# A change to a kernel

A Trainium2 kernel in raw Bass. Each change is traced through the code before it is run; then its result is given, and at the end why.

## The reference

~~~python
import numpy as np
import jax
import jax.numpy as jnp
def _softmax(x, axis=-1):
    return jax.nn.softmax(x, axis=axis)
def _gelu(x):
    return jax.nn.gelu(x, approximate=True)
def _silu(x):
    return jax.nn.silu(x)
def _sigmoid(x):
    return jax.nn.sigmoid(x)
def _layernorm(x, axis=-1, eps=1e-05):
    m = jnp.mean(x, axis=axis, keepdims=True)
    v = jnp.var(x, axis=axis, keepdims=True)
    return (x - m) / jnp.sqrt(v + eps)
def _scatter_add(tgt, idx, src, axis=0):
    return tgt.at[idx].add(src)
def _segment_sum(src, seg, n):
    return jax.ops.segment_sum(src, seg, n)
kernel_name = 'mk_adj_resnorm_d1_adj_r2_bf0363'
def setup_inputs(seed: int=0):
    np.random.seed(seed)
    _w = jnp.asarray
    def _rec_inputs():
        import jax
        import jax.numpy as jnp
        _gk = jax.random.key(seed)
        x = -0.000929 + 1 * jax.random.normal(jax.random.fold_in(_gk, 1), (8192, 128), jnp.float32)
        _a = jax.random.bernoulli(jax.random.fold_in(_gk, 2), 0.000244141, (8192, 8192))
        adj = _a.astype(jnp.int32)
        return (x, adj)
    x, adj = _rec_inputs()
    def _L0_gnn_setup():
        import jax, jax.numpy as jnp
        import numpy as np
        N = 4096
        D_IN = 128
        D_OUT = 128
        ALPHA = 0.2
        NEG = -9000000000000000.0
        key = jax.random.key(seed)
        k1, k2, k3, k4 = jax.random.split(key, 4)
        input = jax.random.normal(k1, (N, D_IN), dtype=jnp.float32)
        adj = jax.random.randint(k2, (N, N), 0, 2, dtype=jnp.int32)
        lim_w = 1.414 * np.sqrt(6.0 / (D_IN + D_OUT))
        W = jax.random.uniform(k3, (D_IN, D_OUT), jnp.float32, -lim_w, lim_w)
        lim_a = 1.414 * np.sqrt(6.0 / (2 * D_OUT + 1))
        a = jax.random.uniform(k4, (2 * D_OUT, 1), jnp.float32, -lim_a, lim_a)
        return {'input': input, 'adj': adj, 'W': W, 'a': a}
    _L0_gnn_all = _L0_gnn_setup()
    _L0_gnn_in = {k: v for k, v in _L0_gnn_all.items() if k in ('W', 'a')}
    del _L0_gnn_all
    return {'x': x, 'adj': adj, 'L0_gnn_W': _L0_gnn_in['W'], 'L0_gnn_a': _L0_gnn_in['a']}
def reference(x, adj, L0_gnn_W, L0_gnn_a):
    import jax
    import jax.numpy as jnp
    def _L0_gnn_ref(input, adj, W, a):
        import jax, jax.numpy as jnp
        import numpy as np
        N = 4096
        D_IN = 128
        D_OUT = 128
        ALPHA = 0.2
        NEG = -9000000000000000.0
        h = input @ W
        a1 = a[:D_OUT, 0]
        a2 = a[D_OUT:, 0]
        e = (h @ a1)[:, None] + (h @ a2)[None, :]
        e = jnp.where(e > 0, e, ALPHA * e)
        e = jnp.where(adj > 0, e, NEG)
        attention = jax.nn.softmax(e, axis=1)
        h_prime = attention @ h
        return jax.nn.elu(h_prime)
    x = _layernorm(x + _L0_gnn_ref(x, adj, L0_gnn_W, L0_gnn_a), axis=-1)
    return x
_drawn_inputs = setup_inputs
def setup_inputs(seed=0):
    import zlib
    import numpy as np
    out = dict(_drawn_inputs(seed))
    spreads = {}
    factors = {}
    for name, (base, spread) in spreads.items():
        noise = np.random.default_rng([zlib.crc32(name.encode()), seed]).standard_normal(out[name].shape)
        drawn = base * np.exp(spread * noise) if base else spread * noise
        out[name] = jnp.asarray(drawn.astype(out[name].dtype))
    for name, factor in factors.items():
        out[name] = (out[name] * factor).astype(out[name].dtype)
    return out
~~~

## The kernel

This version passes the check below. Parts that the changes do not touch are left out, as marked.

~~~python
from contextlib import ExitStack
import concourse.bass as bass
from concourse import mybir
SLOTS = 10
CHUNKS = 3
NEG = -9000000000000000.0
ALPHA = 0.2
EPS = 1e-5
class Steps:
    def __init__(self, eng, sem):
        self.eng, self.sem, self.n = eng, sem, 0
    def after(self, instruction):
        self.n += 1
        instruction.then_inc(self.sem, 1)
        self.eng.wait_ge(self.sem, self.n)
def hold(eng, sem, value, spare):
    eng.wait_ge(sem, value)
    eng.sem_inc(spare, 1)
def graph_attention(nc, x, adj, W, a, out):
    fp32, i32, u32, bf16 = mybir.dt.float32, mybir.dt.int32, mybir.dt.uint32, mybir.dt.bfloat16
    ACT, ALU, AX = mybir.ActivationFunctionType, mybir.AluOpType, mybir.AxisListType
    N, D = x.shape
    P = 128
    assert D == P and adj.shape[0] == N and adj.shape[1] == N
    TILES = N // P
    EDGES = CHUNKS * P
    HALF = N // 2
# ... lines 28 to 30 left out
    PAIR = 2
    GROUPS = 2
    BODY = PAIR * GROUPS
    BODIES = TILES // BODY
    HALVES = 2 * BODY
    LOAD_SLOTS = 4
    SQUARES = 4
    CAND = 2 * 8 * BITS
    PC = PAIR * CHUNKS
    ROW_COL, START_COL = SLOTS, SLOTS + 1
    SENT = SLOTS + 2
# ... lines 42 to 44 left out
    with ExitStack() as stack:
        sb = lambda name, shape, dt: stack.enter_context(nc.sbuf_tensor(name, shape, dt))
        ps = lambda name, shape, dt: stack.enter_context(nc.psum_tensor(name, shape, dt))
        sem = lambda name: stack.enter_context(nc.semaphore(name))
        x_sb = sb("x_sb", [P, TILES, D], fp32)
        adj_sb = sb("adj_sb", [P, LOAD_SLOTS, HALF], i32)
        square = sb("square", [P, SQUARES, HALF], bf16)
        ident = sb("ident", [P, P], fp32)
# ... lines 53 to 57 left out
        before = sb("before", [P, P], fp32)
        edge_iota = sb("edge_iota", [P, EDGES], i32)
        edge_id = sb("edge_id", [P, PC], i32)
        row_iota = sb("row_iota", [P, P], i32)
        slot_iota = sb("slot_iota", [P, SLOTS], i32)
        ones = sb("ones", [P, P], fp32)
        W_sb = sb("W_sb", [P, D], fp32)
        WT_sb = sb("WT_sb", [P, D], fp32)
        a_sb = sb("a_sb", [P, 2], fp32)
        a_bc = sb("a_bc", [P, 2, P], fp32)
# ... lines 68 to 74 stand in the diff
        top_int = sb("top_int", [P, 2 * PAIR, 8], i32)
        bit_set = sb("bit_set", [P, PAIR, CAND], i32)
        code_all = sb("code_all", [P, PAIR, CAND], fp32)
        cand = sb("cand", [P, PAIR, CAND], fp32)
        cand_rest = sb("cand_rest", [P, PAIR, CAND], fp32)
        code = sb("code", [P, PAIR, 16], fp32)
        is_code = sb("is_code", [P, PAIR, SLOTS], fp32)
        found = sb("found", [P, PAIR], fp32)
# ... lines 83 to 88 stand in the diff
        empty = sb("empty", [P, GROUPS, PAIR], fp32)
        sent = sb("sent", [P, PAIR, SENT], fp32)
        row_edge = sb("row_edge", [P, GROUPS, PAIR, EDGES], fp32)
        edge_in = sb("edge_in", [P, PC, SENT], fp32)
        slot_of = sb("slot_of", [P, PC], fp32)
        at_slot = sb("at_slot", [P, GROUPS, PC, SLOTS], fp32)
        own_code = sb("own_code", [P, PC, SLOTS], fp32)
        edge_code = sb("edge_code", [P, PC], fp32)
# ... lines 97 to 104 stand in the diff
        score = sb("score", [P, PAIR, SLOTS], fp32)
        score_l = sb("score_l", [P, PAIR, SLOTS], fp32)
        score_e = sb("score_e", [P, PAIR, SLOTS], fp32)
        weight = sb("weight", [P, PAIR, SLOTS], fp32)
        share = sb("share", [P, PAIR, SLOTS], fp32)
        row_max = sb("row_max", [P, PAIR], fp32)
        w_sum = sb("w_sum", [P, PAIR], fp32)
        w_inv = sb("w_inv", [P, PAIR], fp32)
        own_share = sb("own_share", [P, PC, SLOTS], fp32)
# ... lines 114 to 121 stand in the diff
        stats = sb("stats", [P, PAIR, 6], fp32)
        mean_var = sb("mean_var", [P, PAIR, 2], fp32)
# ... lines 124 to 129 stand in the diff
        n_bad_f = sb("n_bad_f", [P, 1], fp32)
        n_bad = sb("n_bad", [1, 1], i32)
        key = sb("key", [P, TILES], fp32)
# ... lines 133 to 159 left out
        r_y = sb("r_y", [1, D], fp32)
        r_out = sb("r_out", [1, D], fp32)
        fold = ps("fold", [P, LOAD_SLOTS, FOLD], fp32)
        small = ps("small", [P, 512], fp32)
        x_att_ps = ps("x_att_ps", [P, PAIR, 256], fp32)
        h_ps = ps("h_ps", [P, PAIR, 256], fp32)
        misc = ps("misc", [P, 512], fp32)
        starts_ps = small[:, 0:PAIR]
        edge_in_ps = small[:, 64:64 + PC * SENT].rearrange("p (c k) -> p c k", k=SENT)
        t_row_ps = small[:, 192:192 + PAIR * SLOTS].rearrange("p (t k) -> p t k", k=SLOTS)
        share_ps = small[:, 256:256 + PC * SLOTS].rearrange("p (c k) -> p c k", k=SLOTS)
        x_loaded = [sem(f"x_loaded{q}") for q in range(4)]
        weights_loaded = sem("weights_loaded")
        loaded = [sem(f"loaded{s}") for s in range(LOAD_SLOTS)]
        gathered = [sem(f"gathered{g}") for g in range(GROUPS)]
        out_stored = [sem(f"out_stored{g}") for g in range(GROUPS)]
        iotas_ready = sem("iotas_ready")
        v_const = sem("v_const")
        consts_ready = sem("consts_ready")
        w_turned = sem("w_turned")
        wt_ready = sem("wt_ready")
# ... lines 181 to 187 stand in the diff
        listed = sem("listed")
        v_step = sem("v_step")
        starts_made = sem("starts_made")
# ... lines 191 to 196 stand in the diff
        weighed = sem("weighed")
        shared = sem("shared")
        share_sent = sem("share_sent")
        spread_ready = sem("spread_ready")
# ... lines 201 to 209 stand in the diff
        v_rows = sem("v_rows")
        v_row = sem("v_row")
        row_to_pe = sem("row_to_pe")
# ... lines 213 to 219 left out
        sp_spare, pool_spare, act_spare, pe_spare, dve_spare = [
            sem(f"{e}_spare") for e in ("sp", "pool", "act", "pe", "dve")]
        def stage(i, g, k):
            j, place = i - (k - g + 1) // GROUPS, (g - k) % GROUPS
            return None if isinstance(j, int) and not 0 <= j < BODIES else (j, place)
# ... lines 225 to 231 left out
        first = lambda j: isinstance(j, int) and j == 0
        count = lambda j, g: j * GROUPS + (g + 1)
        with nc.Block() as block:
            @block.sync
            def _(sp):
                nc.sync.dma_start(W_sb[:], W).then_inc(weights_loaded, 16)
                with nc.allow_non_contiguous_dma(reason="256 numbers, one per partition"):
                    nc.sync.dma_start(a_sb[:, 0:1], a[D:2 * D, :]).then_inc(weights_loaded, 16)
                    nc.sync.dma_start(a_sb[:, 1:2], a[0:D, :]).then_inc(weights_loaded, 16)
                Q = TILES // 4
                for q in range(4):
                    nc.sync.dma_start(x_sb[:, q * Q:(q + 1) * Q, :],
                                      x_tiles[:, q * Q:(q + 1) * Q, :]).then_inc(x_loaded[q], 16)
# ... lines 245 to 254 left out
                for g in range(GROUPS):
                    sp.wait_ge(out_stored[g], 16 * BODIES)
                sp.wait_ge(n_bad_ready, 1)
                n = sp.value_load(n_bad[0:1, 0:1], min_val=0, max_val=N)
                with sp.If(n > 0):
                    with sp.Fori(0, n) as r:
# ... lines 261 to 264 left out
                        nc.sync.dma_start(x_row[:], x[bass.ds(row, 1), :]).then_inc(row_loaded, 16)
                        hold(sp, row_done, r + 1, sp_spare)
                        nc.sync.dma_start(out[bass.ds(row, 1), :], r_out[:]).then_inc(row_stored, 16)
                        hold(sp, row_stored, (r + 1) * 16, sp_spare)
            @block.gpsimd
            def _(pool):
                nc.gpsimd.iota(offset[:], pattern=[[1, P]], base=0, channel_multiplier=-1).then_inc(iotas_ready, 1)
                nc.gpsimd.iota(code_base[:].rearrange("p t h s b -> p (t h) s b"),
                               pattern=[[0, PAIR], [-HALF, 2], [0, 8], [-FOLD, BITS]], base=N,
                               channel_multiplier=0).then_inc(iotas_ready, 1)
                nc.gpsimd.iota(row_id[:], pattern=[[P, TILES]], base=1, channel_multiplier=1).then_inc(iotas_ready, 1)
                nc.gpsimd.iota(edge_iota[:], pattern=[[1, EDGES]], base=0, channel_multiplier=0).then_inc(iotas_ready, 1)
                nc.gpsimd.iota(edge_id[:].rearrange("p (t c) -> p t c", c=CHUNKS), pattern=[[0, PAIR], [P, CHUNKS]],
                               base=0, channel_multiplier=1).then_inc(iotas_ready, 1)
# ... lines 279 to 284 stand in the diff
                            hold(pool, summed, count(j, g) - GROUPS, pool_spare)
                        for c in range(PC):
                            nc.gpsimd.indirect_dma_start(
                                out=nb[:, g, c, :], out_offset=None, in_=x[:, :],
                                in_offset=bass.IndirectOffsetOnAxis(ap=index[:, g, c:c + 1], axis=0),
# ... lines 290 to 297 stand in the diff
                act.wait_ge(w_turned, 1)
                nc.scalar.copy(WT_sb[:], misc[:, 0:P]).then_inc(wt_ready, 1)
                def square_half(i, g, q):
                    h = g * 2 * PAIR + q
                    act.wait_ge(loaded[h % LOAD_SLOTS], i * (16 * HALVES // LOAD_SLOTS)
# ... lines 303 to 308 stand in the diff
                                         accum_out=half_sum[:, h:h + 1]).then_inc(squared, 1)
                def exp_weights(j, g):
# ... lines 311 to 328 stand in the diff
                        if p3:
# ... lines 330 to 337 stand in the diff
                with act.If(n > 0):
                    with act.Fori(0, n) as r:
                        hold(act, row_to_act, r * 2 + 1, act_spare)
                        nc.scalar.activation(r_w[:], r_e[:], ACT.Exp, bias=r_negmax_bc[:, 0:1],
                                             accum_out=r_wsum[:]).then_inc(act_to_row, 1)
                        hold(act, row_to_act, r * 2 + 2, act_spare)
                        nc.scalar.activation(r_zexp[:], r_zneg[:], ACT.Exp).then_inc(act_to_row, 1)
            @block.tensor
            def _(pe):
                pe.wait_ge(weights_loaded, 48)
                pe.wait_ge(consts_ready, 1)
                nc.tensor.transpose(misc[:, 0:P], W_sb[:], ident[:]).then_inc(w_turned, 1)
                pe.wait_ge(wt_ready, 1)
                for k in range(2):
                    last = nc.tensor.matmul(misc[:, P + k * D:P + (k + 1) * D], a_bc[:, k, :], WT_sb[:],
                                            start=True, stop=True)
                last.then_inc(wa_made, 1)
                for t in range(TILES):
                    if t % (TILES // 4) == 0:
                        pe.wait_ge(x_loaded[t // (TILES // 4)], 16)
                    last = nc.tensor.matmul(x_att_ps[:, 0, 0:1], x_sb[:, t, :], ones[:, 0:1],
# ... lines 359 to 366 stand in the diff
                    if not (first(i) and h < LOAD_SLOTS):
                        pe.wait_ge(picked, i * HALVES + (h + 1 - LOAD_SLOTS))
                    for b in range(BITS):
                        last = nc.tensor.matmul(fold[:, h % LOAD_SLOTS, :], bit_ident[:, b, :],
                                                square[:, h % SQUARES, b * FOLD:(b + 1) * FOLD],
                                                start=b == 0, stop=b == BITS - 1)
                    last.then_inc(folded, 1)
                def chunk_of(g, c):
                    return row_edge[:, g, c // CHUNKS, (c % CHUNKS) * P:(c % CHUNKS + 1) * P]
                def count_starts(j, g):
                    pe.wait_ge(listed, count(j, g))
                    nc.tensor.matmul(starts_ps, before[:], found[:], start=True, stop=True).then_inc(starts_made, 1)
                def fill_edges(j, g):
                    pe.wait_ge(routed, count(j, g))
                    for c in range(PC):
                        last = nc.tensor.matmul(edge_in_ps[:, c, :], chunk_of(g, c), sent[:, c // CHUNKS, :],
                                                start=True, stop=True)
                    last.then_inc(edges_filled, 1)
                def send_scores(j, g):
                    pe.wait_ge(t_ready, count(j, g))
                    for t in range(PAIR):
                        for c in range(CHUNKS):
                            last = nc.tensor.matmul(t_row_ps[:, t, :], edge_row[:, g, t * CHUNKS + c, :],
                                                    t_slot[:, t * CHUNKS + c, :],
                                                    start=c == 0, stop=c == CHUNKS - 1)
                    last.then_inc(t_sent, 1)
                def send_shares(j, g):
                    pe.wait_ge(shared, count(j, g))
                    for c in range(PC):
                        last = nc.tensor.matmul(share_ps[:, c, :], chunk_of(g, c), share[:, c // CHUNKS, :],
                                                start=True, stop=True)
                    last.then_inc(share_sent, 1)
                def sum_neighbours(j, g):
# ... lines 400 to 408 stand in the diff
                    for t in range(PAIR):
                        last = nc.tensor.matmul(h_ps[:, t, 0:D], x_att[:, t, :], W_sb[:], start=True, stop=True)
                    last.then_inc(h_made, 1)
                def body(i):
                    for g in range(GROUPS):
                        now, p1, p2, p3 = (stage(i, g, k) for k in range(4))
                        if now:
                            fold_half(*now, 0)
                        if p1:
                            count_starts(*p1)
                        if p3:
# ... lines 420 to 431 stand in the diff
                        if p2:
                            send_shares(*p2)
                bodies(pe, body)
                pe.wait_ge(bad_counted, 1)
                nc.tensor.matmul(misc[0:1, 0:1], n_bad_f[:], ones[:, 0:1], start=True, stop=True
# ... lines 437 to 439 left out
                with pe.If(n > 0):
                    with pe.Fori(0, n) as r:
                        hold(pe, row_to_pe, r * 6 + 1, pe_spare)
                        nc.tensor.transpose(misc[0:1, 0:P], key_max[:], ident[:]).then_inc(pe_to_row, 1)
# ... lines 444 to 453 left out
                        nc.tensor.transpose(misc[0:1, 0:P], r_max[:], ident[:]).then_inc(pe_to_row, 1)
# ... lines 455 to 459 left out
                        for c in range(TILES):
                            last = nc.tensor.matmul(x_att_ps[:, 0, 0:1], x_sb[:, c, :], r_w[:, c:c + 1],
                                                    start=c == 0, stop=c == TILES - 1)
                        last.then_inc(pe_to_row, 1)
                        hold(pe, row_to_pe, r * 6 + 6, pe_spare)
                        nc.tensor.matmul(h_ps[0:1, 0, 0:D], r_x[:], W_sb[:], start=True, stop=True
                                         ).then_inc(pe_to_row, 1)
                        hold(pe, row_done, r + 1, pe_spare)
            @block.vector
            def _(dve):
# ... lines 470 to 475 stand in the diff
                s.after(nc.vector.tensor_scalar(ident[:], offset[:], 0.0, None, ALU.is_equal))
                for b in range(BITS):
                    last = nc.vector.tensor_scalar(bit_ident[:, b, :], ident[:], float(1 << b), None, ALU.mult)
                s.after(last)
                dve.wait_ge(weights_loaded, 48)
                nc.vector.tensor_scalar(before[:], offset[:], 0.0, None, ALU.is_gt)
                nc.vector.tensor_copy(sent[:, :, ROW_COL], row_id[:, 0:1].to_broadcast([P, PAIR]))
                for k in range(2):
# ... lines 484 to 496 stand in the diff
                    hold(dve, folded, i * HALVES + (h + 1), dve_spare)
                    v.after(nc.vector.max(top_map[:, q, :], fold[:, h % LOAD_SLOTS, :]))
                    nc.vector.max_index(top_col[:, q, :], top_map[:, q, :], fold[:, h % LOAD_SLOTS, :]
                                        ).then_inc(picked, 1)
                def lists(j, g):
# ... lines 502 to 515 left out
                    for t in range(PAIR):
# ... lines 517 to 519 left out
                        last = nc.vector.max(code[:, t, 8:16], cand_rest[:, t, :])
                    v.after(last)
                    nc.vector.tensor_scalar(cap[:, g, :, :], code[:, :, 0:SLOTS], 1e30, NEG,
                                            ALU.mult, ALU.add)
                    nc.vector.tensor_copy(sent[:, :, 0:SLOTS], code[:, :, 0:SLOTS])
                    nc.vector.tensor_tensor(
# ... lines 526 to 553 stand in the diff
                                                    slot_iota[:].unsqueeze(1).to_broadcast(slots),
                                                    slot_of[:].unsqueeze(2).to_broadcast(slots),
                                                    ALU.is_equal))
                    v.after(nc.vector.tensor_tensor(own_code[:], edge_in[:, :, 0:SLOTS],
                                                    at_slot[:, g, :, :], ALU.mult))
                    v.after(nc.vector.reduce_sum(edge_code[:], own_code[:], AX.X))
                    if not first(j):
                        dve.wait_ge(gathered[g], j * (16 * PC))
# ... lines 562 to 576 stand in the diff
                            out=dot[:, c, :], in0=nb[:, g, c, :], in1=wa_bc[:, 0, :], scale=1.0, scalar=0.0,
                            op0=ALU.mult, op1=ALU.add, accum_out=t_edge[:, c:c + 1])
                    v.after(last)
                    nc.vector.tensor_tensor(t_slot[:], at_slot[:, g, :, :],
                                            t_edge[:].unsqueeze(2).to_broadcast([P, PC, SLOTS]),
                                            ALU.mult).then_inc(t_ready, 1)
# ... lines 583 to 590 stand in the diff
                    v.after(nc.vector.reduce_max(row_max[:], score_l[:], AX.X))
                    nc.vector.tensor_tensor(score_e[:], score_l[:],
                                            row_max[:].unsqueeze(2).to_broadcast(slots),
                                            ALU.subtract).then_inc(scored, 1)
                def weights(j, g):
                    dve.wait_ge(weighed, count(j, g))
                    v.after(nc.vector.reduce_sum(w_sum[:], weight[:], AX.X))
                    v.after(nc.vector.reciprocal(w_inv[:], w_sum[:]))
# ... lines 599 to 636 stand in the diff
                        now, p1, p2, p3 = (stage(i, g, k) for k in range(4))
                        dve.sem_clear(v_step)
                        v = Steps(dve, v_step)
                        if now:
                            pick(*now, 0)
                        if p1:
# ... lines 643 to 656 stand in the diff
                            pick(*now, 2)
                        if p2:
                            weights(*p2)
                        if p3:
                            finish(*p3)
# ... lines 662 to 668 stand in the diff
                    for part, st, mv in parts:
                        last = nc.vector.bn_stats(st, part)
                    v.after(last)
                    for part, st, mv in parts:
                        last = nc.vector.bn_aggr(mv, st)
                    v.after(last)
                    v.after(nc.vector.tensor_scalar(var_e, var, EPS, None, ALU.add))
                    v.after(nc.vector.tensor_scalar(guess, var_e.bitcast(i32), 1, None, ALU.logical_shift_right))
                    v.after(nc.vector.tensor_scalar(inv.bitcast(i32), guess, -1.0, float(0x5f3759df),
                                                    ALU.mult, ALU.add))
                    for _ in range(3):
                        v.after(nc.vector.tensor_tensor(t1, inv, inv, ALU.mult))
                        v.after(nc.vector.scalar_tensor_tensor(t2, t1, -0.5, var_e, ALU.mult, ALU.mult))
                        v.after(nc.vector.scalar_tensor_tensor(inv, t2, 1.5, inv, ALU.add, ALU.mult))
# ... lines 683 to 685 left out
                nc.vector.reduce_sum(n_bad_f[:], bad[:], AX.X).then_inc(bad_counted, 1)
                dve.wait_ge(bad_summed, 1)
                nc.vector.tensor_copy(n_bad[:], misc[0:1, 0:1]).then_inc(n_bad_ready, 1)
                dve.wait_ge(n_bad_ready, 1)
                n = dve.value_load(n_bad[0:1, 0:1], min_val=0, max_val=N)
                with dve.If(n > 0):
                    product = adj_sb[:, 0:2, :].bitcast(fp32).rearrange("p s (t c) -> p (s t) c", c=D)
# ... lines 693 to 696 left out
                    with dve.Fori(0, n) as r:
                        dve.sem_clear(v_row)
                        v = Steps(dve, v_row)
                        nc.vector.reduce_max(key_max[:], key[:], AX.X).then_inc(row_to_pe, 1)
                        hold(dve, pe_to_row, r * 8 + 1, dve_spare)
                        v.after(nc.vector.reduce_max(this_key[:], misc[0:1, 0:P], AX.X))
                        nc.vector.tensor_scalar(this_row[:], this_key[:], -1.0, None, ALU.add).then_inc(row_picked, 1)
# ... lines 704 to 709 left out
                        nc.vector.reduce_sum(r_s[:], x_dot[:], AX.X).then_inc(row_to_pe, 1)
# ... lines 711 to 720 left out
                        nc.vector.reduce_max(r_max[:], r_e[:], AX.X).then_inc(row_to_pe, 1)
# ... lines 722 to 725 left out
                        nc.vector.tensor_copy(r_negmax_bc[:], misc[:, P:P + 1]).then_inc(row_to_act, 1)
                        hold(dve, pe_to_row, r * 8 + 7, dve_spare)
                        nc.vector.tensor_copy(r_x[:], x_att_ps[:, 0, 0:1]).then_inc(row_to_pe, 1)
# ... lines 729 to 738 left out
                        nc.vector.tensor_scalar(r_out[:], r_y[:], mean_var[0:1, 0, 0:1], rstd[0:1, 0:1],
                                                ALU.subtract, ALU.mult).then_inc(row_done, 1)
# ... lines 741 to 760 left out
~~~

## The check

Each version is built for the chip and then run in the instruction-level simulator with its race detector on. The run must end, and the outputs must be finite and agree with the reference within bounds. A version can fail by a data race, a semaphore race, a deadlock, NaN or inf, wrong values, a read of memory that it has not written, or a refusal by the build. The simulator fills memory that was never written with NaN and refuses most reads of bytes that still belong to an earlier tile.

## Change 1, to the kernel above

~~~diff
--- before.py
+++ after.py
@@ -68,7 +68,10 @@
         wa_bc = sb("wa_bc", [P, 2, D], fp32)
         x_mean = sb("x_mean", [P, 1], fp32)
         x_mean_bc = sb("x_mean_bc", [P, P], fp32)
-        h_mean = sb("h_mean", [P, D], fp32)
+        s_all = sb("s_all", [P, TILES], fp32)
+        eps_all = sb("eps_all", [P, PAIR], fp32)
+        minus_half = sb("minus_half", [P, PAIR], fp32)
+        minus_one = sb("minus_one", [P, PAIR], fp32)
         half_sum = sb("half_sum", [P, HALVES], fp32)
         top_map = sb("top_map", [P, 2 * PAIR, 8], fp32)
         top_col = sb("top_col", [P, 2 * PAIR, 8], u32)
@@ -83,6 +86,10 @@
         expected = sb("expected", [P, PAIR], fp32)
         short = sb("short", [P, PAIR], fp32)
         ends = sb("ends", [P, PAIR], fp32)
+        half_len = sb("half_len", [P, PAIR], fp32)
+        to_middle = sb("to_middle", [P, PAIR], fp32)
+        middle = sb("middle", [P, PAIR], fp32)
+        from_middle = sb("from_middle", [P, PAIR, EDGES], fp32)
         over = sb("over", [P, PAIR], fp32)
         bad = sb("bad", [P, TILES], fp32)
         cap = sb("cap", [P, GROUPS, PAIR, SLOTS], fp32)
@@ -97,8 +104,6 @@
         index = sb("index", [P, GROUPS, PC], u32)
         edge_row = sb("edge_row", [P, GROUPS, PC, P], fp32)
         nb = sb("nb", [P, GROUPS, PC, D], fp32)
-        x_wa = sb("x_wa", [P, PAIR, D], fp32)
-        s_row = sb("s_row", [P, PAIR], fp32)
         dot = sb("dot", [P, PC, D], fp32)
         t_edge = sb("t_edge", [P, PC], fp32)
         t_slot = sb("t_slot", [P, PC, SLOTS], fp32)
@@ -114,8 +119,8 @@
         edge_w = sb("edge_w", [P, PC], fp32)
         spread = sb("spread", [P, PC, P], fp32)
         x_att = sb("x_att", [P, PAIR, P], fp32)
-        z = sb("z", [P, PAIR, D], fp32)
-        z_neg = sb("z_neg", [P, PAIR, D], fp32)
+        empty_diag = sb("empty_diag", [P, PAIR, P], fp32)
+        z_one = sb("z_one", [P, PAIR, D], fp32)
         z_exp = sb("z_exp", [P, PAIR, D], fp32)
         elu = sb("elu", [P, PAIR, D], fp32)
         y = sb("y", [P, PAIR, D], fp32)
@@ -124,6 +129,8 @@
         var_eps = sb("var_eps", [P, PAIR], fp32)
         guess_i = sb("guess_i", [P, PAIR], i32)
         rstd = sb("rstd", [P, PAIR], fp32)
+        scaled_mean = sb("scaled_mean", [P, PAIR], fp32)
+        shift = sb("shift", [P, PAIR], fp32)
         newton = sb("newton", [P, PAIR], fp32)
         newton2 = sb("newton2", [P, PAIR], fp32)
         y_out = sb("y_out", [P, GROUPS, PAIR, D], fp32)
@@ -181,7 +188,7 @@
         wa_made = sem("wa_made")
         x_summed = sem("x_summed")
         x_mean_ready = sem("x_mean_ready")
-        h_mean_made = sem("h_mean_made")
+        x_mean_turned = sem("x_mean_turned")
         squared = sem("squared")
         folded = sem("folded")
         picked = sem("picked")
@@ -191,6 +198,16 @@
         routed = sem("routed")
         edges_filled = sem("edges_filled")
         indexed = sem("indexed")
+        edge_in_ready = sem("edge_in_ready")
+        edge_row_made = sem("edge_row_made")
+        edge_w_ready = sem("edge_w_ready")
+        stats_ready = sem("stats_ready")
+        p_step = sem("p_step")
+        norm_ready = sem("norm_ready")
+        scaled = sem("scaled")
+        s_ready = sem("s_ready")
+        middle_ready = sem("middle_ready")
+        from_middle_made = sem("from_middle_made")
         t_ready = sem("t_ready")
         t_sent = sem("t_sent")
         scored = sem("scored")
@@ -201,9 +218,7 @@
         summed = sem("summed")
         x_att_ready = sem("x_att_ready")
         h_made = sem("h_made")
-        elu_in = sem("elu_in")
         elu_exp = sem("elu_exp")
-        out_ready = sem("out_ready")
         bad_counted = sem("bad_counted")
         bad_summed = sem("bad_summed")
         n_bad_ready = sem("n_bad_ready")
@@ -279,6 +294,28 @@
                 nc.gpsimd.iota(row_iota[:], pattern=[[1, P]], base=1, channel_multiplier=0).then_inc(iotas_ready, 1)
                 nc.gpsimd.iota(slot_iota[:], pattern=[[1, SLOTS]], base=0, channel_multiplier=0).then_inc(iotas_ready, 1)
                 pool.wait_ge(consts_ready, 1)
+                def edges_to_rows(j, g):
+                    hold(pool, edge_in_ready, count(j, g), pool_spare)
+                    for c in range(PC):
+                        last = nc.gpsimd.tensor_scalar(edge_row[:, g, c, :], row_iota[:],
+                                                       edge_in[:, c, ROW_COL:ROW_COL + 1], None, ALU.is_equal)
+                    last.then_inc(edge_row_made, 1)
+                def spread_weights(j, g):
+                    hold(pool, edge_w_ready, count(j, g), pool_spare)
+                    nc.gpsimd.tensor_tensor(spread[:], edge_row[:, g, :, :],
+                                            edge_w[:].unsqueeze(2).to_broadcast([P, PC, P]),
+                                            ALU.mult).then_inc(spread_ready, 1)
+                def norm_factors(j, g):
+                    hold(pool, stats_ready, count(j, g), pool_spare)
+                    if not (first(j) and g == 0):
+                        hold(pool, scaled, count(j, g) - 1, pool_spare)
+                    pool.sem_clear(p_step)
+                    v = Steps(pool, p_step)
+                    v.after(nc.gpsimd.tensor_tensor(var_eps[:], mean_var[:, :, 1], eps_all[:], ALU.add))
+                    v.after(nc.gpsimd.tensor_tensor(rstd[:], var_eps[:], minus_half[:], ALU.pow))
+                    v.after(nc.gpsimd.tensor_tensor(scaled_mean[:], mean_var[:, :, 0], rstd[:], ALU.mult))
+                    nc.gpsimd.tensor_tensor(shift[:], scaled_mean[:], minus_one[:], ALU.mult
+                                            ).then_inc(norm_ready, 1)
                 def gather(j, g):
                         hold(pool, indexed, count(j, g), pool_spare)
                         if not first(j):
@@ -290,8 +327,14 @@
                                 bounds_check=N - 1, oob_is_err=False).then_inc(gathered[g], 16)
                 def body(i):
                     for g in range(GROUPS):
-                        if stage(i, g, 0):
-                            gather(i, g)
+                        p1, p2, p3 = (stage(i, g, k) for k in (1, 2, 3))
+                        if p1:
+                            edges_to_rows(*p1)
+                            gather(*p1)
+                        if p3:
+                            norm_factors(*p3)
+                        if p2:
+                            spread_weights(*p2)
                 bodies(pool, body)
             @block.scalar
             def _(act):
@@ -303,6 +346,8 @@
                                 + 16 * (h // LOAD_SLOTS + 1))
                     if not (first(i) and h < SQUARES):
                         act.wait_ge(folded, i * HALVES + (h + 1 - SQUARES))
+                    if first(i) and h == SQUARES - 1:
+                        act.wait_ge(s_ready, 1)
                     if q == 0 and not first(i):
                         act.wait_ge(listed, count(i, g) - GROUPS)
                     nc.scalar.activation(square[:, h % SQUARES, :], adj_sb[:, h % LOAD_SLOTS, :], ACT.Square,
@@ -311,18 +356,44 @@
                     act.wait_ge(scored, count(j, g))
                     nc.scalar.activation(weight[:], score_e[:], ACT.Exp).then_inc(weighed, 1)
                 def exp_elu(j, g):
-                    act.wait_ge(elu_in, count(j, g))
-                    nc.scalar.activation(z_exp[:], z_neg[:], ACT.Exp).then_inc(elu_exp, 1)
+                    act.wait_ge(h_made, count(j, g))
+                    nc.scalar.activation(z_exp[:], h_ps[:, :, 0:D], ACT.Exp).then_inc(elu_exp, 1)
+                def distances(j, g):
+                    act.wait_ge(middle_ready, count(j, g))
+                    for t in range(PAIR):
+                        last = nc.scalar.activation(from_middle[:, t, :], edge_iota[:], ACT.Abs,
+                                                    bias=middle[:, t:t + 1])
+                    last.then_inc(from_middle_made, 1)
+                def copy_sums(j, g):
+                    act.wait_ge(summed, count(j, g))
+                    nc.scalar.copy(x_att[:], x_att_ps[:, :, 0:P]).then_inc(x_att_ready, 1)
+                def scale(j, g):
+                    act.wait_ge(norm_ready, count(j, g))
+                    if not first(j):
+                        act.wait_ge(out_stored[g], j * 16)
+                    for t in range(PAIR):
+                        last = nc.scalar.activation(y_out[:, g, t, :], y[:, t, :], ACT.Identity,
+                                                    bias=shift[:, t:t + 1], scale=rstd[:, t:t + 1])
+                    last.then_inc(scaled, 1)
                 def store(j, g):
-                    act.wait_ge(out_ready, count(j, g))
+                    act.wait_ge(scaled, count(j, g))
                     nc.scalar.dma_start(out_tiles[:, bass.ds(j * BODY + g * PAIR, PAIR), :],
                                         y_out[:, g, :, :]).then_inc(out_stored[g], 16)
                 def body(i):
                     for g in range(GROUPS):
-                        now, p2, p3 = (stage(i, g, k) for k in (0, 2, 3))
+                        now, p1, p2, p3, p4 = (stage(i, g, k) for k in range(5))
                         if now:
                             square_half(*now, 0)
+                        if p4:
+                            scale(*p4)
+                            store(*p4)
+                        if now:
                             square_half(*now, 1)
+                        if p1:
+                            distances(*p1)
+                        if p3:
+                            copy_sums(*p3)
+                        if now:
                             square_half(*now, 2)
                         if p2:
                             exp_weights(*p2)
@@ -330,8 +401,6 @@
                             exp_elu(*p3)
                         if now:
                             square_half(*now, 3)
-                        if p3:
-                            store(*p3)
                 bodies(act, body)
                 act.wait_ge(n_bad_ready, 1)
                 n = act.value_load(n_bad[0:1, 0:1], min_val=0, max_val=N)
@@ -359,8 +428,7 @@
                                             start=t == 0, stop=t == TILES - 1)
                 last.then_inc(x_summed, 1)
                 pe.wait_ge(x_mean_ready, 1)
-                nc.tensor.matmul(h_ps[:, 0, 0:D], x_mean_bc[:], W_sb[:], start=True, stop=True
-                                 ).then_inc(h_mean_made, 1)
+                nc.tensor.transpose(misc[:, 0:P], x_mean_bc[:], ident[:]).then_inc(x_mean_turned, 1)
                 def fold_half(i, g, q):
                     h = g * 2 * PAIR + q
                     pe.wait_ge(squared, i * HALVES + (h + 1))
@@ -400,9 +468,10 @@
                     pe.wait_ge(spread_ready, count(j, g))
                     for t in range(PAIR):
                         for c in range(CHUNKS):
-                            last = nc.tensor.matmul(x_att_ps[:, t, 0:P], nb[:, g, t * CHUNKS + c, :],
-                                                    spread[:, t * CHUNKS + c, :],
-                                                    start=c == 0, stop=c == CHUNKS - 1)
+                            nc.tensor.matmul(x_att_ps[:, t, 0:P], nb[:, g, t * CHUNKS + c, :],
+                                             spread[:, t * CHUNKS + c, :], start=c == 0, stop=False)
+                        last = nc.tensor.matmul(x_att_ps[:, t, 0:P], x_mean_bc[:], empty_diag[:, t, :],
+                                                start=False, stop=True)
                     last.then_inc(summed, 1)
                 def times_W(j, g):
                     pe.wait_ge(x_att_ready, count(j, g))
@@ -420,12 +489,12 @@
                             sum_neighbours(*p3)
                         if now:
                             fold_half(*now, 1)
-                        if p1:
-                            fill_edges(*p1)
                         if p2:
                             send_scores(*p2)
                         if p3:
                             times_W(*p3)
+                        if p1:
+                            fill_edges(*p1)
                         if now:
                             fold_half(*now, 2)
                             fold_half(*now, 3)
@@ -470,6 +539,9 @@
                 s = Steps(dve, v_const)
                 nc.vector.memset(nb[:], 0.0)
                 nc.vector.memset(ones[:], 1.0)
+                nc.vector.memset(minus_half[:], -0.5)
+                nc.vector.memset(minus_one[:], -1.0)
+                nc.vector.memset(eps_all[:], EPS)
                 for b in range(BITS):
                     nc.vector.memset(bit_mask[:, b:b + 1], 1 << b)
                 dve.wait_ge(iotas_ready, 7)
@@ -484,13 +556,21 @@
                     last = nc.vector.tensor_scalar(a_bc[:, k, :], ones[:], a_sb[:, k:k + 1], None, ALU.mult)
                 last.then_inc(consts_ready, 1)
                 dve.wait_ge(wa_made, 1)
-                nc.vector.tensor_copy(wa_bc[:].rearrange("p k c -> p (k c)"), misc[:, P:3 * P])
+                s.after(nc.vector.tensor_copy(wa_bc[:].rearrange("p k c -> p (k c)"), misc[:, P:3 * P]))
+                product = square[:, SQUARES - 1, :].bitcast(fp32).rearrange("p (t c) -> p t c", c=D)
+                quarter = HALF * 2 // 4 // D
+                for q in range(TILES // quarter):
+                    dve.wait_ge(x_loaded[q * quarter * 4 // TILES], 16)
+                    s.after(nc.vector.tensor_tensor(product, x_sb[:, q * quarter:(q + 1) * quarter, :],
+                                                    wa_bc[:, 1:2, :].to_broadcast([P, quarter, D]), ALU.mult))
+                    s.after(nc.vector.reduce_sum(s_all[:, q * quarter:(q + 1) * quarter], product, AX.X))
+                nc.vector.engine_nop().then_inc(s_ready, 1)
                 dve.wait_ge(x_summed, 1)
                 s.after(nc.vector.tensor_scalar(x_mean[:], x_att_ps[:, 0, 0:1], 1.0 / N, None, ALU.mult))
                 nc.vector.tensor_scalar(x_mean_bc[:], ones[:], x_mean[:, 0:1], None, ALU.mult
                                         ).then_inc(x_mean_ready, 1)
-                dve.wait_ge(h_mean_made, 1)
-                s.after(nc.vector.tensor_copy(h_mean[:], h_ps[:, 0, 0:D]))
+                dve.wait_ge(x_mean_turned, 1)
+                s.after(nc.vector.tensor_copy(x_mean_bc[:], misc[:, 0:P]))
                 v = None
                 def pick(i, g, q):
                     h = g * 2 * PAIR + q
@@ -526,28 +606,32 @@
                         expected[:], half_sum[:, g * 2 * PAIR:(g + 1) * 2 * PAIR:2],
                         half_sum[:, g * 2 * PAIR + 1:(g + 1) * 2 * PAIR:2], ALU.add)
                     v.after(nc.vector.tensor_scalar(is_code[:], code[:, :, 0:SLOTS], 0.0, None, ALU.is_gt))
-                    nc.vector.reduce_sum(found[:], is_code[:], AX.X).then_inc(listed, 1)
+                    v.after(nc.vector.reduce_sum(found[:], is_code[:], AX.X))
+                    nc.vector.tensor_scalar(to_middle[:], found[:], -0.5, 0.5, ALU.mult, ALU.add)
+                    nc.vector.tensor_scalar(half_len[:], found[:], 0.5, None, ALU.mult).then_inc(listed, 1)
                 def route(j, g):
                     dve.wait_ge(starts_made, count(j, g))
+                    nc.vector.scalar_tensor_tensor(middle[:], starts_ps, -1.0, to_middle[:], ALU.mult, ALU.add
+                                                   ).then_inc(middle_ready, 1)
                     nc.vector.tensor_copy(sent[:, :, START_COL], starts_ps)
                     nc.vector.tensor_tensor(short[:], found[:], expected[:], ALU.not_equal)
                     v.after(nc.vector.tensor_tensor(ends[:], starts_ps, found[:], ALU.add))
-                    for t in range(PAIR):
-                        last = nc.vector.tensor_scalar(row_edge[:, g, t, :], edge_iota[:],
-                                                       sent[:, t, START_COL:START_COL + 1], None, ALU.is_ge)
-                    v.after(last)
-                    for t in range(PAIR):
-                        last = nc.vector.scalar_tensor_tensor(row_edge[:, g, t, :], edge_iota[:],
-                                                              ends[:, t:t + 1], row_edge[:, g, t, :],
-                                                              ALU.is_lt, ALU.mult)
-                    last.then_inc(routed, 1)
                     v.after(nc.vector.tensor_scalar(over[:], ends[:], float(EDGES), None, ALU.is_gt))
                     nc.vector.tensor_tensor(bad[:, bass.ds(j * BODY + g * PAIR, PAIR)], short[:],
                                             over[:], ALU.max)
+                def rows_to_edges(j, g):
+                    dve.wait_ge(from_middle_made, count(j, g))
+                    for t in range(PAIR):
+                        last = nc.vector.tensor_scalar(row_edge[:, g, t, :], from_middle[:, t, :],
+                                                       half_len[:, t:t + 1], None, ALU.is_lt)
+                    last.then_inc(routed, 1)
                 def indices(j, g):
                     slots = [P, PC, SLOTS]
                     dve.wait_ge(edges_filled, count(j, g))
-                    v.after(nc.vector.tensor_copy(edge_in[:], edge_in_ps))
+                    if not (first(j) and g == 0):
+                        dve.wait_ge(edge_row_made, count(j, g) - 1)
+                    nc.vector.tensor_copy(edge_in[:], edge_in_ps).then_inc(edge_in_ready, 1)
+                    dve.wait_ge(edge_in_ready, count(j, g))
                     v.after(nc.vector.tensor_tensor(slot_of[:], edge_id[:], edge_in[:, :, START_COL],
                                                     ALU.subtract))
                     v.after(nc.vector.tensor_tensor(at_slot[:, g, :, :],
@@ -562,15 +646,7 @@
                     nc.vector.tensor_scalar(index[:, g, :], edge_code[:], -1.0, float(N),
                                             ALU.mult, ALU.add).then_inc(indexed, 1)
                     nc.vector.tensor_scalar(empty[:, g, :], found[:], 0.0, None, ALU.is_equal)
-                    big = [P, PC, P]
-                    nc.vector.tensor_tensor(edge_row[:, g, :, :], row_iota[:].unsqueeze(1).to_broadcast(big),
-                                            edge_in[:, :, ROW_COL:ROW_COL + 1].to_broadcast(big),
-                                            ALU.is_equal)
                 def neighbour_scores(j, g):
-                    mine = bass.ds(j * BODY + g * PAIR, PAIR)
-                    v.after(nc.vector.tensor_tensor(x_wa[:], x_sb[:, mine, :],
-                                                    wa_bc[:, 1:2, :].to_broadcast([P, PAIR, D]), ALU.mult))
-                    nc.vector.reduce_sum(s_row[:], x_wa[:], AX.X)
                     dve.wait_ge(gathered[g], (j + 1) * (16 * PC))
                     for c in range(PC):
                         last = nc.vector.tensor_tensor_reduce(
@@ -583,8 +659,9 @@
                 def scores(j, g):
                     slots = [P, PAIR, SLOTS]
                     dve.wait_ge(t_sent, count(j, g))
-                    v.after(nc.vector.tensor_tensor(score[:], t_row_ps,
-                                                    s_row[:].unsqueeze(2).to_broadcast(slots), ALU.add))
+                    mine = s_all[:, bass.ds(j * BODY + g * PAIR, PAIR)]
+                    v.after(nc.vector.tensor_tensor(score[:], t_row_ps, mine.unsqueeze(2).to_broadcast(slots),
+                                                    ALU.add))
                     v.after(nc.vector.scalar_tensor_tensor(score_l[:], score[:], ALPHA, score[:],
                                                            ALU.mult, ALU.max))
                     v.after(nc.vector.tensor_tensor(score_l[:], score_l[:], cap[:, g, :, :], ALU.min))
@@ -599,38 +676,28 @@
                     nc.vector.tensor_tensor(share[:], weight[:],
                                             w_inv[:].unsqueeze(2).to_broadcast([P, PAIR, SLOTS]),
                                             ALU.mult).then_inc(shared, 1)
-                def spread_weights(j, g):
+                def edge_weights(j, g):
                     dve.wait_ge(share_sent, count(j, g))
                     v.after(nc.vector.tensor_tensor(own_share[:], share_ps, at_slot[:, g, :, :], ALU.mult))
-                    v.after(nc.vector.reduce_sum(edge_w[:], own_share[:], AX.X))
-                    nc.vector.tensor_tensor(spread[:], edge_row[:, g, :, :],
-                                            edge_w[:].unsqueeze(2).to_broadcast([P, PC, P]),
-                                            ALU.mult).then_inc(spread_ready, 1)
-                def copy_sums(j, g):
-                    dve.wait_ge(summed, count(j, g))
-                    nc.vector.tensor_copy(x_att[:], x_att_ps[:, :, 0:P]).then_inc(x_att_ready, 1)
-                def elu_parts(j, g):
-                    dve.wait_ge(h_made, count(j, g))
-                    for t in range(PAIR):
-                        last = nc.vector.scalar_tensor_tensor(z[:, t, :], h_mean[:], empty[:, g, t:t + 1],
-                                                              h_ps[:, t, 0:D], ALU.mult, ALU.add)
-                    v.after(last)
-                    nc.vector.tensor_scalar(z_neg[:], z[:], 0.0, None, ALU.min).then_inc(elu_in, 1)
+                    nc.vector.reduce_sum(edge_w[:], own_share[:], AX.X).then_inc(edge_w_ready, 1)
+                    for t in range(PAIR):
+                        nc.vector.tensor_scalar(empty_diag[:, t, :], ident[:], empty[:, g, t:t + 1], None, ALU.mult)
                 def finish(j, g):
+                    mine = bass.ds(j * BODY + g * PAIR, PAIR)
                     dve.wait_ge(elu_exp, count(j, g))
-                    v.after(nc.vector.scalar_tensor_tensor(elu[:], z[:], 0.0, z_exp[:], ALU.max, ALU.add))
-                    mine = bass.ds(j * BODY + g * PAIR, PAIR)
+                    v.after(nc.vector.tensor_scalar(z_one[:], z_exp[:], 1.0, None, ALU.min))
+                    v.after(nc.vector.scalar_tensor_tensor(elu[:], h_ps[:, :, 0:D], 1.0, z_one[:],
+                                                           ALU.add, ALU.max))
+                    if not (first(j) and g == 0):
+                        dve.wait_ge(scaled, count(j, g) - 1)
                     v.after(nc.vector.scalar_tensor_tensor(y[:], elu[:], -1.0, x_sb[:, mine, :],
                                                            ALU.add, ALU.add))
-                    norm(v, y, [(y[:, t, :], stats[:, t, :], mean_var[:, t, :]) for t in range(PAIR)],
-                         mean_var[:, :, 1], var_eps[:], guess_i[:], rstd[:], newton[:], newton2[:])
-                    if not first(j):
-                        dve.wait_ge(out_stored[g], j * 16)
-                    for t in range(PAIR):
-                        last = nc.vector.tensor_scalar(y_out[:, g, t, :], y[:, t, :],
-                                                       mean_var[:, t, 0:1], rstd[:, t:t + 1],
-                                                       ALU.subtract, ALU.mult)
-                    last.then_inc(out_ready, 1)
+                    for t in range(PAIR):
+                        last = nc.vector.bn_stats(stats[:, t, :], y[:, t, :])
+                    v.after(last)
+                    for t in range(PAIR):
+                        last = nc.vector.bn_aggr(mean_var[:, t, :], stats[:, t, :])
+                    last.then_inc(stats_ready, 1)
                 def body(i):
                     nonlocal v
                     for g in range(GROUPS):
@@ -643,14 +710,12 @@
                             route(*p1)
                         if p2:
                             neighbour_scores(*p2)
-                        if p3:
-                            copy_sums(*p3)
                         if now:
                             pick(*now, 1)
+                        if p1:
+                            rows_to_edges(*p1)
                         if p2:
                             scores(*p2)
-                        if p3:
-                            elu_parts(*p3)
                         if p1:
                             indices(*p1)
                         if now:
@@ -662,7 +727,7 @@
                         if now:
                             pick(*now, 3)
                         if p2:
-                            spread_weights(*p2)
+                            edge_weights(*p2)
                         if now:
                             lists(*now)
                 def norm(v, y, parts, var, var_e, guess, inv, t1, t2):
~~~

### Trace

1. Hunks in order.
 - Buffers: `h_mean`, `x_wa`, `s_row`, `z` and `z_neg` go. `s_all`, three constant tiles, `half_len`, `to_middle`, `middle`, `from_middle`, `empty_diag`, `z_one`, `scaled_mean` and `shift` come.
 - Semaphores: `h_mean_made`, `elu_in` and `out_ready` go. `x_mean_turned`, `edge_in_ready`, `edge_row_made`, `edge_w_ready`, `stats_ready`, `p_step`, `norm_ready`, `scaled`, `s_ready`, `middle_ready` and `from_middle_made` come.
 - GpSimd: gains `edges_to_rows`, `spread_weights` and `norm_factors`; `gather` moves to `p1`.
 - ScalarE: gains `distances`, `copy_sums` and `scale`; `store` moves to stage 4.
 - TensorE: a transpose of `x_mean_bc` into `misc`, an extra matmul in `x_att_ps`, and `fill_edges` later.
 - VectorE: `s_all` is made up front, `route` is split, and `edge_weights` writes `empty_diag`; `finish` reads `h_ps`.

2. Stage arithmetic. N = 8192 gives TILES 64, BODIES 16 and 32 groups. With T = 2i + g, `stage(i, g, k)` selects group T − k. For k = 4, g = 1, j = i − 2, so the last group (31) is scaled at T = 35, i = 17. Stage 3 already needed i = 17 (g = 0, j = i − 2, place 1). The body of `bodies` is left out, but stage 4 needs no further i. Its first use is T = 4, i = 2, j = 0.

3. Setup. `product` is `square` slot 3: 4096 bf16 = 8192 bytes = 2048 fp32 = 16 tiles of 128. `quarter` = 8192 // 4 // 128 = 16, so q runs 0..3 and waits on `x_loaded[q]`. ScalarE's first write of that slot, h = 3, waits `s_ready`, which follows the last `s.after`. Closed.

4. Mean. `x_mean_bc[d, :]` holds mean[d]; the transpose makes `misc[k, d]` = mean[d], copied back after `x_mean_turned`. `matmul(x_att_ps[:, t, 0:P], x_mean_bc[:], empty_diag[:, t, :])` gives mean[d]·empty[row]. Each t finishes its accumulation before the next `start` clears the bank's bits, so the two halves of the bank do not disturb each other, by the Trainium skill's PSUM page. Values are right.

5. Row membership. `middle` = −start − found/2 + 0.5, so the test is |e − start − (len − 1)/2| < len/2. For len 2, start 5: e = 5 and 6 give 0.5 < 1, e = 4 gives 1.5. For len 0 nothing is below 0. Correct. `half_len` and `to_middle` precede the `listed` increment, which `starts_made` covers.

6. ELU: max(h + 1, min(exp(h), 1)) − 1 is right. Does `times_W` at T + 1 overwrite `h_ps` while `finish` at T reads it? TensorE waits `x_att_ready`; ScalarE reaches `copy_sums` only after `scale(*p4)`, which waits `norm_ready`, which follows `stats_ready` of that same `finish`. Closed, and `z_exp` by the same chain.

7. Normalisation. `norm_factors` of group c waits `scaled` ≥ c (counting from zero), so group c − 1 has been read from `rstd` and `shift`. `finish` waits the same before writing `y`, which also protects `mean_var`. `p_step` is cleared after its third increment was waited for; the fourth instruction uses `norm_ready`. All operands are SBUF, as GpSimd requires. Whether `ALU.pow` is accepted there the Trainium skill does not say.

8. Deadlock? At T, ScalarE runs scale(T−4), whose factors come from GpSimd at T − 1, after VectorE's finish at T − 1. TensorE runs sum(T−3), fold 1, send_scores(T−2), times_W(T−3), fill_edges(T−1). VectorE's `rows_to_edges` needs `distances`, which needs only `route`, done earlier. `indices` needs `fill_edges`; its extra wait is on `edge_row_made` of T − 2, done at T − 1. `finish` needs `exp_elu`, which follows `scores`. `edge_weights` needs `send_shares`, after fold 3, after `square_half` 3, after `exp_elu`. No cycle.

9. `edge_w` and `spread` reuse. The next `edge_weights` waits `share_sent`, which TensorE issues after `sum_neighbours` that waited `spread_ready` and read `spread`. Closed. `edge_in` reuse is closed by `edge_row_made`.

10. `edge_row` before `send_scores`. TensorE waits `t_ready`, which follows `gathered[g]`. `edge_row_made` is waited for only by the next `indices`, later in VectorE's order. So on that path the write reaches TensorE only by GpSimd's program order, from `edges_to_rows` to the gather DMAs. The Trainium skill's GPSIMD page warns that consecutive Pool instructions are no barrier between its cores; whether the gather's descriptor work follows all eight cores' writes is not stated. A possible unordered read, not settled.

11. `empty_diag`. The lines are
 `nc.vector.reduce_sum(edge_w[:], own_share[:], AX.X).then_inc(edge_w_ready, 1)`
 and only afterwards `nc.vector.tensor_scalar(empty_diag[:, t, :], ...)`, twice, with no increment. The reader is TensorE's `sum_neighbours`, whose wait is `spread_ready`. GpSimd raises it after waiting `edge_w_ready`, which fires before the two writes. So that chain does not cover them. Does another?

12. Middle trip, T = 10: group 7 has `empty_diag` written at T = 9, then VectorE's `lists` of group 9 ends with `listed`, after several `v.after` waits. At T = 10 TensorE runs `count_starts(*p1)` first, waiting `listed` of group 9, then `sum_neighbours` of group 7. Ordered, by an unrelated semaphore.

13. The end. Group 30 has `empty_diag` written at T = 32 (i = 16, g = 0). There `now` is None, so no `lists` follows. At T = 33, p1 would be group 32, so `count_starts` is skipped, as is `fold_half`. TensorE goes from `send_shares` of group 30 to `sum_neighbours` of group 30 with only `spread_ready` ≥ 31. GpSimd's last dependence on VectorE before that increment is `edge_w_ready` ≥ 31, ahead of both writes. Group 31 at T = 34 is the same. Nothing printed orders the write and the matmul read. A stale diagonal would give group 30 the flags of group 29.

14. Reverse direction: group 31's `empty_diag` write waits `share_sent`, issued after sum of group 30 in TensorE order. Closed. Only the read after write is open.

15. Space: the largest additions are `from_middle` (3072 bytes) and `empty_diag` (1024), while `x_wa`, `z_neg` and `h_mean` give back 2560. The growth is small.

16. Weighing. The values are right and the waits have no cycle. The `empty_diag` write is unordered with TensorE's read in the last two groups on every schedule, even if timing usually favours the write, since GpSimd's `spread` multiply runs between. The `edge_row` read in step 10 is a weaker candidate of the same kind, met earlier. A data race is the forecast; the remaining doubt is the unseen body of `bodies`, which might order the tail.

Verdict before the run: it fails with a data race (chance of passing: 22 in 100).

### Result

The version failed with a data race.

~~~text
RaceCondition: Single-core race (core 0)
READ(edge_row) without proper synchronization with prior op WRITE(edge_row) which is Pool instruction #13, but this READ is only synchronized with Pool instructions through #12.
Prior Instruction I-246 :  PL TensorScalarPtr out=[dt.float32@edge_row_set:[[1536, 128], [1, 128]]] in=[dt.int32@row_iota_set:[[128, 128], [1, 128]], dt.float32@edge_in_set+10:[[72, 128], [1, 1]]] op0=AluOpType.is_equal reverse0=False op1=AluOpType.bypass reverse1=False apply_transpose=False is_tensor_scalar_addr=False is_scalar_tensor_tensor=False is_tensor_tensor_scan=False negate_second_output=False 
Current Instruction I-1131 :  PE Matmult wait:S[t_ready]>=1 out=[dt.float32@small_set+192:[[512, 128], [1, 10]]] in=[dt.float32@t_slot_set:[[60, 128], [1, 10]], dt.float32@edge_row_set:[[1536, 128], [1, 128]]] start_tensor_calc=True stop_tensor_calc=False tile_size=(128, 128) tile_position=(0, 0) 
~~~

## Trying a fix

Step 10 found it: Pool's `edge_row` write I-246, Pool #13, is outside PE I-1131's `t_ready` wait, which covers Pool only through #12. `send_scores` must also wait on `edge_row_made`. Step 11's `empty_diag` writes have the same slip; they belong before the `edge_w_ready` increment.

~~~diff
--- before.py
+++ after.py
@@ -453,4 +453,5 @@
                 def send_scores(j, g):
                     pe.wait_ge(t_ready, count(j, g))
+                    pe.wait_ge(edge_row_made, count(j, g))
                     for t in range(PAIR):
                         for c in range(CHUNKS):
@@ -680,7 +681,7 @@
                     dve.wait_ge(share_sent, count(j, g))
                     v.after(nc.vector.tensor_tensor(own_share[:], share_ps, at_slot[:, g, :, :], ALU.mult))
+                    for t in range(PAIR):
+                        nc.vector.tensor_scalar(empty_diag[:, t, :], ident[:], empty[:, g, t:t + 1], None, ALU.mult)
                     nc.vector.reduce_sum(edge_w[:], own_share[:], AX.X).then_inc(edge_w_ready, 1)
-                    for t in range(PAIR):
-                        nc.vector.tensor_scalar(empty_diag[:, t, :], ident[:], empty[:, g, t:t + 1], None, ALU.mult)
                 def finish(j, g):
                     mine = bass.ds(j * BODY + g * PAIR, PAIR)
~~~

`edge_row_made` rises on the last of the six Pool writes, and GpSimd issues them before the gather, so the wait adds no cycle. The path through `share_sent` and `edge_w_ready` then also orders GpSimd's own read in `spread_weights`. `empty_diag` is now covered by `edge_w_ready` and `spread_ready`, still after `share_sent`. No space is added. A pass is likely; `ALU.pow` on GpSimd and the left-out lines remain the risk. Chance of passing: 82 in 100.

The patched version failed with a data race.

~~~text
PsumBankConflict: PSUM bank conflict (core 0): DVE READ(small) and the earlier PE WRITE(small) both use PSUM bank 4, partitions 0-31, and nothing orders them: the earlier instruction is PE instruction #168 and engine DVE is only synchronized with PE instructions through #162. Two engines may not access one 2048-byte PSUM bank within the same 32-partition quadrant at the same time, reads included and whether or not their bytes overlap (here partitions 0-127 on PE and 0-127 on DVE): the bank is one single-ported RAM per partition and the hardware does not arbitrate. On trn2 the NEFF runs to completion and NRT reports TRAINIUM_NC_ERROR_TYPE_PSUM_COLLISION (NRT_EXEC_COMPLETED_WITH_ERR, code 1004), a colliding read can return corrupted data and a colliding Activation or DVE write is mostly dropped; measured for every pairing of a PE write, an Activation read or write and a DVE read or write in one block, clean across quadrants and across banks. Order the two with a semaphore wait, or put them on different banks. (neuron-cc's scheduler fences such pairs, in a pass concourse does not run; T
~~~

### A second try, on top of the first

The `edge_row` race is gone, and a fault that it hid shows. `starts_ps`, `edge_in_ps`, `t_row_ps` and `share_ps` share the bank of `small`. DVE is synchronized through PE #162 but PE wrote #168: a gap of six, as many as the PC matmuls of `fill_edges` after `send_scores`. Change 1 moved `fill_edges(*p1)` behind `send_scores(*p2)`. Its only wait, `routed`, now rises in `rows_to_edges`, before `scores` reads `t_row_ps`. PE can therefore fill edges during that read. `fill_edges` of group c has to wait until `scores` of group c − 1 has read the bank; `scored` at `count(j, g) - 1` says so and keeps the new order. Likely the message names the first such pair; it is cut at its end.

~~~diff
--- before.py
+++ after.py
@@ -447,4 +447,6 @@
                 def fill_edges(j, g):
                     pe.wait_ge(routed, count(j, g))
+                    if not (first(j) and g == 0):
+                        pe.wait_ge(scored, count(j, g) - 1)
                     for c in range(PC):
                         last = nc.tensor.matmul(edge_in_ps[:, c, :], chunk_of(g, c), sent[:, c // CHUNKS, :],
~~~

`scores` of group c − 1 needs only `t_sent`, issued earlier by TensorE, so the wait closes no cycle, and `indices` comes later on VectorE. The other uses of the bank are ordered: `send_scores` by `t_ready`, `send_shares` by `shared`, `count_starts` by `listed`. The next `scored` increment needs a later `t_sent`, so it cannot race the wait. `x_att_ps` and `h_ps` look ordered through `x_att_ready` and `norm_ready`. The unproved `ALU.pow` remains. Chance of passing: 85 in 100.

The patched version passed the check.

The pass confirms both new waits and leaves the forecast's doubt about `ALU.pow` unfounded for the build and the simulator; the patched version was not run on a chip. The patch cures both reported faults. `scored` rises with the fourth instruction after the one that reads the bank, so `fill_edges` waits for more than the read itself. Issuing it before `send_scores` again would also order the pair, but undo that move. The `empty_diag` hunk was tested by no run alone, so it is not proven.

## Why change 1 failed

The Trainium skill's GPSIMD page bears on the first fault: completion gates what waits on the instruction's semaphore, and does not hold back the next Pool instruction; here `t_ready`, behind the gather DMAs' `gathered[g]`, covers Pool only through #12. Before, VectorE wrote `edge_row` ahead of its own `t_ready`. The PSUM page decides the second: two engines' accesses to one bank and quadrant need order, whatever the bytes. Before, `fill_edges` preceded `send_scores`, so `t_sent` covered it.

The trace in hindsight. The trace forecast a race mainly from another pair, `empty_diag`. Step 10 found the reported buffer and the missing wait, but left it "not settled"; the result settles it.

Step 16 is false in calling the `edge_row` read "a weaker candidate": it is reported at the first group, while the other pair was argued only for groups 30 and 31.

The trace missed the bank conflict. Step 1 notes "`fill_edges` later" and step 8 follows the new order, but only in search of a cycle. Neither asks which VectorE reads of `small` that move leaves unordered.

The `empty_diag` race of steps 11 to 13 is likely but was not reported by a run, and rests partly on the unseen `bodies`. The patched version lacks it: the writes now precede the `reduce_sum` that raises `edge_w_ready`.

To carry over. When a write moves from VectorE to GpSimd, check that every reader on another engine is ordered behind a semaphore raised by that write itself or after its completion; a later gather DMA does not show that the write has completed. When matmuls move, recheck every other engine's access to their PSUM bank in the quadrants they write, not only to their bytes.
